# A change to a kernel

A Trainium2 kernel in raw Bass for eight cores. Each change is traced through the code before it is run; then its result is given, and at the end why.

## The inputs

From the reference program:

~~~python
kernel_name = 'mk_seq_postln_d1_jaxref_1024_1cb6d5'
def setup_inputs(seed: int = 0):
    np.random.seed(seed)
    _w = jnp.asarray
    def _L0_attn_setup():
        import jax, jax.numpy as jnp
        import numpy as np
        NUM_HEADS = 16
        key = jax.random.key(seed)
        kx, kq, kk, kv = jax.random.split(key, 4)
        N, S, D = (2, 4096, 1024)
        scale = 1.0 / np.sqrt(D)
        x = jax.random.normal(kx, (N, S, D), dtype=jnp.float32)
        Wq = jax.random.normal(kq, (D, D), dtype=jnp.float32) * scale
        Wk = jax.random.normal(kk, (D, D), dtype=jnp.float32) * scale
        Wv = jax.random.normal(kv, (D, D), dtype=jnp.float32) * scale
        return {'x': x, 'Wq': Wq, 'Wk': Wk, 'Wv': Wv}
    _L0_attn_in = _L0_attn_setup()
    def _L0_ffn_setup():
        import jax, jax.numpy as jnp
        import numpy as np
        HIDDEN = 1024
        NUM_EXPERTS = 16
        TOP_K = 6
        EPS = 1e-10
        key = jax.random.key(seed)
        k1, k2, k3, k4 = jax.random.split(key, 4)
        tokens = jax.random.normal(k1, (4, 2048, HIDDEN), dtype=jnp.float32)
        bound = 1.0 / np.sqrt(HIDDEN)
        router_w = jax.random.uniform(k2, (NUM_EXPERTS, HIDDEN), jnp.float32, -bound, bound)
        router_b = jax.random.uniform(k3, (NUM_EXPERTS,), jnp.float32, -bound, bound)
        expert_w = jax.random.normal(k4, (NUM_EXPERTS, HIDDEN, HIDDEN), dtype=jnp.float32) / np.sqrt(HIDDEN)
        return {'tokens': tokens, 'router_w': router_w, 'router_b': router_b, 'expert_w': expert_w}
    _L0_ffn_in = _L0_ffn_setup()
    _d = {
        "L0_attn_x": _L0_attn_in["x"],
        "L0_attn_Wq": _L0_attn_in["Wq"],
        "L0_attn_Wk": _L0_attn_in["Wk"],
        "L0_attn_Wv": _L0_attn_in["Wv"],
        "L0_ffn_router_w": _L0_ffn_in["router_w"],
        "L0_ffn_router_b": _L0_ffn_in["router_b"],
        "L0_ffn_expert_w": _L0_ffn_in["expert_w"],
    }
    _x0 = _d["L0_attn_x"]
    _d["L0_attn_x"] = jax.random.normal(jax.random.fold_in(jax.random.key(seed), 1), (4, 4096, 1024), dtype=_x0.dtype)
    del _x0
    return _d
~~~

## The kernel

This version passes the check below.

~~~python
import numpy as np
import ml_dtypes
import concourse.bass as bass
import concourse.mybir as mybir
from concourse.bass_utils import run_bass_kernel_spmd
dt = mybir.dt
AF = mybir.ActivationFunctionType
ALU = mybir.AluOpType
AX = mybir.AxisListType
BF16 = ml_dtypes.bfloat16
D = 1024
SQ = 4096
TOK = 2048
NE = 16
CH = 8
NPAIR = 8
NSEC = SQ // 512
NKC = SQ // 128
NQB = TOK // 256
NT = TOK // 128
WPB = NKC // 2
LEAD = 3
NWIN = NPAIR * NQB * WPB
EPS_LN = 1e-5
EPS_MOE = 1e-10
ABSENT = 256.0
SLOTS = 64
NPE = NE // 2
NU = NPE * NT
VW = 66
RING = 6
class Line:
    def __init__(self, sem):
        self.sem = sem
        self.n = 0
        self.fns = []
        self.passed = {}
    def do(self, fn):
        self.fns.append(fn)
    def tick(self, fn):
        self.n += 1
        self.fns.append(lambda e: fn(e).then_inc(self.sem, 1))
        return (self.sem, self.n)
    def wait(self, token):
        if token is None:
            return
        sem, v = token
        if self.passed.get(id(sem), 0) >= v:
            return
        self.passed[id(sem)] = v
        self.fns.append(lambda e: e.wait_ge(sem, v))
def build():
    nc = bass.Bass("TRN2", target_bir_lowering=False)
    d_xs = nc.dram_tensor("xs", [NSEC, 128, 4096], dt.float32, kind="ExternalInput").ap()
    d_xtm = nc.dram_tensor("xtm", [TOK, D], dt.float32, kind="ExternalInput").ap()
    d_wp = nc.dram_tensor("wp", [NPAIR, 128, 3072], dt.float32, kind="ExternalInput").ap()
    d_rw = nc.dram_tensor("rw", [128, CH * NE], dt.float32, kind="ExternalInput").ap()
    d_rb = nc.dram_tensor("rb", [128, 2 * NE], dt.float32, kind="ExternalInput").ap()
    d_ew = nc.dram_tensor("ew", [NE, 128, CH * D], dt.float32, kind="ExternalInput").ap()
    d_cb = nc.dram_tensor("cb", [128, 384], dt.bfloat16, kind="ExternalInput").ap()
    d_ci = nc.dram_tensor("ci", [128, 144], dt.float32, kind="ExternalInput").ap()
    d_y = nc.dram_tensor("y", [TOK, D], dt.float32, kind="ExternalOutput").ap()
    cms = []
    def alloc(name, shape, dtype, psum=False):
        cm = nc.psum_tensor(name, shape, dtype) if psum else nc.sbuf_tensor(name, shape, dtype)
        cms.append(cm)
        return cm.__enter__()
    def mksem(name):
        cm = nc.semaphore(name)
        cms.append(cm)
        return cm.__enter__()
    CB = alloc("s_CB", [128, 384], dt.bfloat16)
    CI = alloc("s_CI", [128, 144], dt.float32)
    idb, before, ones = CB[:, 0:128], CB[:, 128:256], CB[:, 256:384]
    rwb = alloc("s_rwb", [128, CH * NE], dt.bfloat16)
    rb2 = alloc("s_rb2", [128, 2 * NE], dt.float32)
    XT = alloc("s_XT", [128, NSEC * 4096], dt.bfloat16)
    ACC = alloc("s_ACC", [128, NT * D], dt.float32)
    KV = alloc("s_KV", [128, 2 * (SQ + NKC * 2 * VW + TOK)], dt.bfloat16)
    WP = alloc("s_WP", [128, 2 * 3072], dt.bfloat16)
    PR = alloc("s_PR", [128, RING * 1024], dt.bfloat16)
    X1B = alloc("s_X1B", [128, 2 * D], dt.bfloat16)
    OB = alloc("s_OB", [128, 264], dt.float32)
    TMP = alloc("s_TMP", [128, 256], dt.float32)
    RZ = alloc("s_RZ", [128, 4], dt.float32)
    GT = alloc("s_GT", [128, NT * NE], dt.float32)
    RK = alloc("s_RK", [128, NT * NE], dt.float32)
    CNT = alloc("s_CNT", [1, NT * NE], dt.float32)
    G3 = alloc("s_G3", [128, NT * NE * 3], dt.bfloat16)
    SB = alloc("s_SB", [128, 2 * NE], dt.bfloat16)
    GR = alloc("s_GR", [128, 2 * NE], dt.float32)
    GS = alloc("s_GS", [128, 4], dt.float32)
    OGS = alloc("s_OGS", [128, 1], dt.float32)
    FLG = alloc("s_FLG", [1, 2 * NPE], dt.int32)
    EP2 = alloc("s_EP2", [128, NT], dt.float32)
    ST = alloc("s_ST", [128, 12], dt.float32)
    MV = alloc("s_MV", [128, NT * 2], dt.float32)
    LV = alloc("s_LV", [128, NT], dt.float32)
    RS = alloc("s_RS", [128, NT], dt.float32)
    LG = alloc("s_LG", [128, 32], dt.float32)
    EX = alloc("s_EX", [128, 32], dt.float32)
    SL = alloc("s_SL", [128, 32], dt.float32)
    M8 = alloc("s_M8", [128, 16], dt.float32)
    SM = alloc("s_SM", [128, 20], dt.float32)
    PS = alloc("s_PS", [128, 4096], dt.float32, psum=True)
    def bank(i, w=512):
        return PS[:, i * 512: i * 512 + w]
    def kt_buf(c):
        return KV[:, (c % 2) * SQ: (c % 2 + 1) * SQ]
    VOFF = 2 * SQ
    VSZ = NKC * 2 * VW
    def v_buf(c):
        return KV[:, VOFF + (c % 2) * VSZ: VOFF + (c % 2 + 1) * VSZ]
    QOFF = VOFF + 2 * VSZ
    def q_buf(c):
        return KV[:, QOFF + (c % 2) * TOK: QOFF + (c % 2 + 1) * TOK]
    def w_buf(c, m):
        o = (c % 2) * 3072 + m * 1024
        return WP[:, o: o + 1024]
    def xsec(s):
        return XT[:, s * 4096: (s + 1) * 4096]
    def acc(t, lo=0, hi=D):
        return ACC[:, t * D + lo: t * D + hi]
    EWB = [XT[:, 16384:24576], XT[:, 24576:32768], KV[:, 0:8192], KV[:, 8192:16384]]
    gC = mksem("gC")
    gK = mksem("gK")
    gX = [mksem(f"gX{s}") for s in range(NSEC)]
    gW = [mksem("gW0"), mksem("gW1")]
    gE = [mksem(f"gE{i}") for i in range(4)]
    yA = [mksem(f"yA{i}") for i in range(NQB)]
    yO = mksem("yO")
    T = Line(mksem("tS"))
    V = Line(mksem("vS"))
    S = Line(mksem("sS"))
    G = Line(mksem("pS"))
    Y = Line(mksem("yS"))
    def load(line, dst, src, sem):
        line.do(lambda e: e.dma_start(out=dst, in_=src).then_inc(sem, 16))
    def vdrain():
        V.do(lambda v: v.drain())
    w_tok = {}
    x_tok = {}
    def load_w(c, gate=None):
        G.wait(gate)
        load(G, WP[:, (c % 2) * 3072: (c % 2 + 1) * 3072], d_wp[c], gW[c % 2])
        for m in range(3):
            w_tok[(c, m)] = (gW[c % 2], 16 * (c // 2 + 1))
    load(G, WP[:, 0:1024], d_wp[0][:, 0:1024], gK)
    w_tok[(0, 0)] = (gK, 16)
    for s in range(NSEC):
        load(G, xsec(s), d_xs[s], gX[s])
        x_tok[s] = (gX[s], 16)
        if s == 0:
            load(G, WP[:, 1024:3072], d_wp[0][:, 1024:3072], gW[0])
            w_tok[(0, 1)] = w_tok[(0, 2)] = (gW[0], 16)
    load_w(1)
    load(G, rwb[:, :], d_rw, gC)
    load(G, CB[:, :], d_cb, gC)
    load(G, CI[:, :], d_ci, gC)
    load(G, rb2[:, :], d_rb, gC)
    const_tok = (gC, 64)
    x0_tok = {}
    Y.wait(x_tok[NSEC - 2])
    for t in range(NT):
        load(Y, acc(t), d_xtm[t * 128:(t + 1) * 128, :], yA[t // 2])
        x0_tok[t // 2] = (yA[t // 2], 32)
    V.do(lambda v: v.memset(KV[:, VOFF:VOFF + 2 * VSZ], 1.0))
    vdrain()
    free = {b: [] for b in range(8)}
    fill_banks = [[7, 2, 3]]
    fu = [0]
    k_tok, q_tok, v_tok = {}, {}, {}
    unfinished = [False]
    def claim(b):
        for tok in free[b]:
            T.wait(tok)
    def fill_bank():
        b = fill_banks[0][fu[0] % len(fill_banks[0])]
        fu[0] += 1
        claim(b)
        return b
    def unit_kq(c, s, m):
        b = fill_bank()
        T.wait(w_tok[(c, m)])
        T.wait(x_tok[s])
        for dc in range(CH):
            def mm(t, dc=dc):
                return t.matmul(bank(b), w_buf(c, m)[:, dc * 128:(dc + 1) * 128],
                                xsec(s)[:, dc * 512:(dc + 1) * 512],
                                start=(dc == 0), stop=(dc == CH - 1))
            unfinished[0] = dc < CH - 1
            if dc < CH - 1:
                T.do(mm)
            else:
                done = T.tick(mm)
            if dc < CH - 1:
                yield 1
        V.wait(done)
        dst = (kt_buf(c) if m == 0 else q_buf(c))[:, s * 512:(s + 1) * 512]
        tok = V.tick(lambda v: v.tensor_copy(dst, bank(b)))
        free[b] = [tok]
        (k_tok if m == 0 else q_tok)[(c, s)] = tok
        yield 1
    def unit_v(c, s):
        b = fill_bank()
        T.wait(w_tok[(c, 2)])
        T.wait(x_tok[s])
        for tt in range(4):
            for dc in range(CH):
                def mm(t, dc=dc, tt=tt):
                    return t.matmul(
                        PS[:, b * 512 + tt * 128: b * 512 + (tt + 1) * 128],
                        xsec(s)[:, dc * 512 + tt * 128: dc * 512 + (tt + 1) * 128],
                        w_buf(c, 2)[:, dc * 128:(dc + 1) * 128],
                        start=(dc == 0), stop=(dc == CH - 1))
                if (tt, dc) != (3, CH - 1):
                    T.do(mm)
                else:
                    done = T.tick(mm)
                unfinished[0] = (tt, dc) != (3, CH - 1)
                if dc % 4 == 3 and unfinished[0]:
                    yield 1
        V.wait(done)
        dst = v_buf(c).rearrange("p (k h w) -> p k h w", h=2, w=VW)[:, s * 4:(s + 1) * 4, :, 0:64]
        src = bank(b).rearrange("p (k h w) -> p k h w", h=2, w=64)
        tok = V.tick(lambda v: v.tensor_copy(dst, src))
        free[b] = [tok]
        v_tok[(c, s)] = tok
        yield 1
    def run(unit):
        for _ in unit:
            pass
    act = {}
    pending = []
    def fill(steps):
        while steps > 0:
            if not pending:
                break
            if next(pending[0], None) is None:
                pending.pop(0)
                continue
            steps -= 1
            if not unfinished[0]:
                break
    def next_up(units):
        i = 1 if unfinished[0] else 0
        pending[i:i] = units
    def settle():
        while unfinished[0]:
            next(pending[0])
    def need(table, key):
        while key not in table:
            if next(pending[0], None) is None:
                pending.pop(0)
        return table[key]
    order = [(0, qb, 4 * s + 2 * k) for s in range(NSEC) for qb in range(LEAD) for k in range(2)]
    order += [(c, qb, 2 * w) for c in range(NPAIR) for qb in range(NQB) for w in range(WPB)
              if c > 0 or qb >= LEAD]
    NLEAD = LEAD * WPB
    def slot_of(n):
        return n % 2 if n < NLEAD + 2 else (n - NLEAD - 2) % 3
    def acc_bank(c, qb):
        return (6, 4, 5)[qb] if c == 0 and qb < LEAD else 6
    def scores(n):
        c, qb, kc = order[n]
        i = slot_of(n)
        claim(2 * i)
        claim(2 * i + 1)
        T.wait(need(k_tok, (c, kc // 4)))
        T.wait(need(q_tok, (c, qb // 2)))
        for k in range(2):
            for h in range(2):
                def mm(t, h=h, k=k):
                    rows = slice(h * 64, (h + 1) * 64)
                    o = (2 * i + h) * 512 + k * 256
                    return t.matmul(PS[:, o:o + 256],
                                    kt_buf(c)[rows, (kc + k) * 128:(kc + k + 1) * 128],
                                    q_buf(c)[rows, qb * 256:(qb + 1) * 256],
                                    start=True, stop=True, tile_position=(h * 64, 0))
                if (k, h) == (1, 1):
                    done = T.tick(mm)
                else:
                    T.do(mm)
        S.wait(done)
        act[n] = S.tick(lambda s: s.activation(
            PR[:, (n % RING) * 1024:(n % RING + 1) * 1024],
            PS[:, i * 1024:(i + 1) * 1024], AF.Exp, bias=-3.0, scale=0.125))
        free[2 * i] = free[2 * i + 1] = [act[n]]
    def values(n):
        c, qb, kc = order[n]
        T.wait(act[n])
        T.wait(need(v_tok, (c, kc // 4)))
        ab = acc_bank(c, qb)
        if kc == 0:
            claim(ab)
        for k in range(2):
            for h in range(2):
                for q in range(2):
                    def mm(t, h=h, q=q, k=k):
                        o = ab * 512 + (h * 2 + q) * VW
                        p = (n % RING) * 1024 + h * 512 + k * 256 + q * 128
                        v0 = ((kc + k) * 2 + h) * VW
                        return t.matmul(PS[:, o:o + 65], PR[:, p:p + 128],
                                        v_buf(c)[:, v0:v0 + 65],
                                        start=(kc + k == 0 and h == 0 and q == 0),
                                        stop=(kc + k == NKC - 1), skip_group_check=True)
                    if kc + k == NKC - 1 and h == 1 and q == 1:
                        epilogue(c, qb, T.tick(mm))
                    else:
                        T.do(mm)
    epi_tok = {}
    def epilogue(c, qb, done):
        ob = OB[:, :]
        vdrain()
        V.wait(done)
        ab = acc_bank(c, qb)
        tok = V.tick(lambda v: v.tensor_copy(
            ob.rearrange("p (g w) -> p g w", w=VW)[:, :, 0:65],
            bank(ab, 264).rearrange("p (g w) -> p g w", w=VW)[:, :, 0:65]))
        free[ab] = [tok]
        epi_tok[(c, qb)] = tok
        V.wait(x0_tok[qb])
        o = ob.rearrange("p (h q w) -> p h q w", h=2, w=VW)
        rz = RZ[:, :].rearrange("p (h q) -> p h q", h=2)
        tmp = TMP[:, :].rearrange("p (h q w) -> p h q w", h=2, w=64)
        a = ACC[:, qb * 2 * D:(qb + 1) * 2 * D].rearrange("p (q w) -> p q w", q=2)
        vdrain()
        V.do(lambda v: v.reciprocal(rz, o[:, :, :, 64]))
        vdrain()
        for h in range(2):
            V.do(lambda v, h=h: v.tensor_tensor(
                tmp[:, h], o[:, h, :, 0:64],
                rz[:, h].unsqueeze(2).to_broadcast([128, 2, 64]), ALU.mult))
        vdrain()
        for h in range(2):
            lo = (2 * c + h) * 64
            V.do(lambda v, h=h, lo=lo: v.tensor_tensor(
                a[:, :, lo:lo + 64], tmp[:, h], a[:, :, lo:lo + 64], ALU.add))
    x1_tok, x1t_tok, gate_tok, mv_tok, rs_tok = {}, {}, {}, {}, {}
    def mv(t, k):
        return MV[:, t * 2 + k: t * 2 + k + 1]
    def stats(t):
        vdrain()
        for k in range(2):
            V.do(lambda v, k=k: v.bn_stats(ST[:, k * 6:(k + 1) * 6], acc(t, k * 512, (k + 1) * 512)))
        vdrain()
        mv_tok[t] = V.tick(lambda v: v.bn_aggr(MV[:, t * 2: t * 2 + 2], ST[:, :]))
    def rstd(t, n):
        S.wait(mv_tok[t + n - 1])
        var = MV[:, t * 2:(t + n) * 2].rearrange("p (i k) -> p i k", k=2)[:, :, 1]
        S.do(lambda s: s.activation(LV[:, t:t + n], var, AF.Ln, bias=eps_ap[:, :], scale=1.0))
        S.do(lambda s: s.drain())
        tok = S.tick(lambda s: s.activation(RS[:, t:t + n], LV[:, t:t + n], AF.Exp,
                                            bias=0.0, scale=-0.5))
        for i in range(n):
            rs_tok[t + i] = tok
    eps_ap = alloc("s_eps", [128, 1], dt.float32)
    V.do(lambda v: v.memset(eps_ap[:, :], EPS_LN))
    def x1b(t):
        return XT[:, t * D:(t + 1) * D]
    def x1t(t):
        return X1B[:, (t % 2) * D:(t % 2 + 1) * D]
    def normal1(t):
        V.wait(rs_tok[t])
        V.do(lambda v: v.tensor_scalar(x1b(t), acc(t), mv(t, 0), RS[:, t:t + 1],
                                       ALU.subtract, ALU.mult))
        x1_tok[t] = V.tick(lambda v: v.tensor_scalar(acc(t), acc(t), mv(t, 0), RS[:, t:t + 1],
                                                     ALU.subtract, ALU.mult))
    def turn1(t, half):
        T.wait(x1_tok[t])
        T.wait(const_tok)
        b = fill_bank()
        for cc in range(4):
            def mm(t_, cc=cc):
                d0 = (half * 4 + cc) * 128
                return t_.matmul(PS[:, b * 512 + cc * 128: b * 512 + (cc + 1) * 128],
                                 x1b(t)[:, d0:d0 + 128], idb, start=True, stop=True)
            if cc < 3:
                T.do(mm)
            else:
                done = T.tick(mm)
        unfinished[0] = False
        V.wait(done)
        dst = x1t(t)[:, half * 512:(half + 1) * 512]
        x1t_tok[t] = V.tick(lambda v: v.tensor_copy(dst, bank(b)))
        free[b] = [x1t_tok[t]]
        yield 1
    lg_tok = {}
    ex_tok = {}
    later = {}
    step = [0]
    def at(m, fn):
        later.setdefault(m, []).append(fn)
    def logits(qb):
        b = fill_bank()
        T.wait(x1t_tok[qb * 2 + 1])
        for i in range(2):
            t = qb * 2 + i
            for dc in range(CH):
                def mm(t_, t=t, i=i, dc=dc):
                    return t_.matmul(PS[:, b * 512 + i * NE: b * 512 + (i + 1) * NE],
                                     x1t(t)[:, dc * 128:(dc + 1) * 128],
                                     rwb[:, dc * NE:(dc + 1) * NE],
                                     start=(dc == 0), stop=(dc == CH - 1))
                if (i, dc) != (1, CH - 1):
                    T.do(mm)
                else:
                    done = T.tick(mm)
        V.wait(done)
        V.wait(const_tok)
        V.wait(ex_tok[qb - 1] if qb else None)
        assert qb == 0 or qb - 1 in gate_tok
        free[b] = [V.tick(lambda v: v.tensor_tensor(LG[:, :], bank(b, 2 * NE), rb2[:, :], ALU.add))]
        l3 = LG[:, :].rearrange("p (i e) -> p i e", i=2)
        vdrain()
        V.do(lambda v: v.reduce_max(SM[:, 0:2], l3, axis=AX.X))
        vdrain()
        lg_tok[qb] = V.tick(lambda v: v.tensor_tensor(
            l3, l3, SM[:, 0:2].unsqueeze(2).to_broadcast([128, 2, NE]), ALU.subtract))
        pieces = gating(qb)
        at(step[0] + 2, lambda: router_exp(qb))
        for k in range(4):
            at(step[0] + 3 + k, lambda: next(pieces))
        at(step[0] + 7, lambda: next_up([ranks(qb)]))
        yield 1
    def router_exp(qb):
        S.wait(lg_tok[qb])
        ex_tok[qb] = S.tick(lambda s: s.activation(EX[:, :], LG[:, :], AF.Exp, bias=0.0, scale=1.0))
    def gating(qb):
        V.wait(ex_tok[qb])
        e3 = EX[:, :].rearrange("p (i e) -> p i e", i=2)
        s3 = SL[:, :].rearrange("p (i e) -> p i e", i=2)
        m3 = M8[:, :].rearrange("p (i k) -> p i k", i=2)
        def sm(k):
            return SM[:, k * 2:(k + 1) * 2]
        def wide(ap):
            return ap.unsqueeze(2).to_broadcast([128, 2, NE])
        V.do(lambda v: v.reduce_sum(sm(1), e3, axis=AX.X))
        for i in range(2):
            V.do(lambda v, i=i: v.max(M8[:, i * 8:(i + 1) * 8], EX[:, i * NE:(i + 1) * NE]))
        vdrain()
        yield
        V.do(lambda v: v.reciprocal(sm(2), sm(1)))
        V.do(lambda v: v.reduce_sum(sm(3), m3[:, :, 0:6], axis=AX.X))
        V.do(lambda v: v.tensor_tensor(s3, e3, m3[:, :, 5:6].to_broadcast([128, 2, NE]), ALU.is_ge))
        vdrain()
        V.do(lambda v: v.tensor_tensor(sm(4), sm(3), sm(2), ALU.mult))
        vdrain()
        V.do(lambda v: v.tensor_scalar(sm(5), sm(4), EPS_MOE, None, ALU.add))
        vdrain()
        V.do(lambda v: v.reciprocal(sm(6), sm(5)))
        vdrain()
        V.do(lambda v: v.tensor_tensor(sm(7), sm(4), sm(6), ALU.mult))
        V.do(lambda v: v.tensor_tensor(sm(8), sm(2), sm(6), ALU.mult))
        vdrain()
        yield
        V.do(lambda v: v.tensor_scalar(EP2[:, qb * 2:(qb + 1) * 2], sm(7), EPS_MOE, None, ALU.mult))
        V.do(lambda v: v.tensor_scalar(sm(9), sm(7), EPS_MOE, None, ALU.max))
        vdrain()
        V.do(lambda v: v.reciprocal(sm(1), sm(9)))
        vdrain()
        V.do(lambda v: v.tensor_tensor(sm(3), sm(8), sm(1), ALU.mult))
        vdrain()
        V.do(lambda v: v.tensor_tensor(e3, e3, wide(sm(3)), ALU.mult))
        vdrain()
        g3 = GT[:, qb * 32:(qb + 1) * 32].rearrange("p (i e) -> p i e", i=2)
        V.do(lambda v: v.tensor_tensor(g3, s3, e3, ALU.mult))
        V.do(lambda v: v.tensor_copy(SB[:, :], SL[:, :]))
        yield
        vdrain()
        g = GT[:, qb * 32:(qb + 1) * 32]
        parts = G3[:, qb * 96:(qb + 1) * 96].rearrange("p (e k) -> p e k", k=3)
        V.do(lambda v: v.tensor_copy(parts[:, :, 0], g))
        vdrain()
        V.do(lambda v: v.tensor_tensor(GR[:, :], g, parts[:, :, 0], ALU.subtract))
        vdrain()
        V.do(lambda v: v.tensor_copy(parts[:, :, 1], GR[:, :]))
        vdrain()
        V.do(lambda v: v.tensor_tensor(GR[:, :], GR[:, :], parts[:, :, 1], ALU.subtract))
        vdrain()
        gate_tok[qb] = V.tick(lambda v: v.tensor_copy(parts[:, :, 2], GR[:, :]))
        vdrain()
        yield
    rank_tok = {}
    def ranks(qb):
        T.wait(gate_tok[qb])
        b = fill_bank()
        T.do(lambda t: t.matmul(bank(b, 32), before, SB[:, :], start=True, stop=True))
        done = T.tick(lambda t: t.matmul(PS[:, b * 512 + 32:b * 512 + 64], ones, SB[:, :],
                                         start=True, stop=True))
        unfinished[0] = False
        V.wait(done)
        V.do(lambda v: v.scalar_tensor_tensor(RK[:, qb * 32:(qb + 1) * 32], SL[:, :], -ABSENT,
                                              bank(b, 32), ALU.mult, ALU.add))
        rank_tok[qb] = V.tick(lambda v: v.tensor_copy(
            CNT[:, qb * 32:(qb + 1) * 32], PS[0:1, b * 512 + 32:b * 512 + 64]))
        free[b] = [rank_tok[qb]]
        vdrain()
        if qb == NQB - 1:
            at(step[0] + 2, flags)
        yield 1
    e_tok, eps_tok = {}, {}
    p_tok, pt_tok, gs_tok, xs_tok, e_end, hi_tok, lo_tok, sc_tok = ({} for _ in range(8))
    YB, GB, OB2, MB = (0, 1, 2), 4, (3, 6), 7
    def load_e(e, gates=()):
        for gate in gates:
            G.wait(gate)
        load(G, EWB[e % 4], d_ew[e], gE[e % 4])
        e_tok[e] = (gE[e % 4], 16 * (e // 4 + 1))
    def put(u):
        return WP[:, 4096 + (u % 3) * 128: 4096 + (u % 3 + 1) * 128]
    def xs(u):
        return WP[:, (u % 3) * 1024:(u % 3 + 1) * 1024]
    def pts(u):
        return PR[:, 4096 + (u % 4) * 128: 4096 + (u % 4 + 1) * 128]
    def hi(u):
        return PR[:, (u % 2) * 1024:(u % 2 + 1) * 1024]
    def lo(u):
        return PR[:, 2048 + (u % 2) * 1024: 2048 + (u % 2 + 1) * 1024]
    OXS, OPUT, OPT = WP[:, 3072:4096], WP[:, 4480:4608], PR[:, 4608:4736]
    OX, OG3 = WP[:, 4608:5632], WP[:, 5632:5638]
    def put_op(v, dst, rank, first):
        return v.tensor_tensor(
            dst.rearrange("p (i s) -> p i s", i=2),
            CI[:, first:first + SLOTS].unsqueeze(1).to_broadcast([128, 2, SLOTS]),
            rank.unsqueeze(2).to_broadcast([128, 2, SLOTS]),
            ALU.is_equal)
    def turn_mms(gates, m):
        o = MB * 512
        mms = []
        for i in range(2):
            c = slice(i * 64, (i + 1) * 64)
            mms.append(lambda t_, c=c, i=i: t_.matmul(
                PS[c, o:o + 128], m[:, c], idb, start=True, stop=True, tile_position=(0, i * 64)))
        for i in range(2):
            c = slice(i * 64, (i + 1) * 64)
            mms.append(lambda t_, c=c, i=i: t_.matmul(
                PS[c, o + 128:o + 131], m[:, c], gates[:, i * 3:(i + 1) * 3], start=True, stop=True,
                tile_position=(0, i * 64)))
        return mms
    def gather_mms(x, m):
        mms = []
        for dc in range(CH):
            for i in range(2):
                def mm(t_, dc=dc, i=i):
                    o = GB * 512 + dc * 128
                    return t_.matmul(PS[i * 64:(i + 1) * 64, o:o + 128],
                                     x[:, dc * 128 + i * 64: dc * 128 + (i + 1) * 64], m,
                                     start=True, stop=True, tile_position=(0, i * 64))
                mms.append(mm)
        return mms
    def expert_mms(p, jh, b, x):
        mms = []
        for dc in range(CH):
            for i in range(2):
                def mm(t_, dc=dc, i=i):
                    w = EWB[(2 * p + i) % 4]
                    return t_.matmul(PS[i * 64:(i + 1) * 64, b * 512:(b + 1) * 512],
                                     x[:, dc * 128 + i * 64: dc * 128 + (i + 1) * 64],
                                     w[:, dc * D + jh * 512: dc * D + (jh + 1) * 512],
                                     start=(dc == 0), stop=(dc == CH - 1),
                                     tile_position=(0, i * 64))
                mms.append(mm)
        return mms
    def back_mms(jh, m, high, low):
        mms = []
        for k, y in enumerate((high, low)):
            for i in range(2):
                def mm(t_, k=k, y=y, i=i):
                    return t_.matmul(PS[i * 64:(i + 1) * 64, OB2[jh] * 512:(OB2[jh] + 1) * 512],
                                     m[:, i * 64:(i + 1) * 64], y[:, jh * 512:(jh + 1) * 512],
                                     start=(k == 0), stop=(k == 1), tile_position=(0, i * 64))
                mms.append(mm)
        return mms
    def all_mms(mms):
        for mm in mms[:-1]:
            T.do(mm)
        return T.tick(mms[-1])
    seq = ([(0, t) for t in range(12)] + [(1, t) for t in range(8)]
           + [(0, t) for t in range(12, NT)] + [(1, t) for t in range(8, NT)]
           + [(p, t) for p in range(2, NPE) for t in range(NT)])
    def place(u):
        p, t = seq[u]
        V.wait(rank_tok[t // 2])
        V.wait(const_tok)
        V.wait(xs_tok.get(u - 3))
        p_tok[u] = V.tick(lambda v: put_op(
            v, put(u), RK[:, t * NE + 2 * p: t * NE + 2 * p + 2], 0))
    def gather(u):
        p, t = seq[u]
        T.wait(p_tok[u])
        T.wait(const_tok)
        claim(MB)
        done = all_mms(turn_mms(G3[:, (t * NE + 2 * p) * 3:(t * NE + 2 * p + 2) * 3], put(u)))
        S.wait(done)
        S.wait(sc_tok.get((u - 4, 1)))
        pt_tok[u] = S.tick(lambda s: s.activation(pts(u), bank(MB, 128), AF.Copy, bias=0.0, scale=1.0))
        V.wait(pt_tok[u])
        V.wait(hi_tok.get((u - 4, 1)))
        gs_tok[u] = V.tick(lambda v: v.reduce_sum(
            GS[:, u % 4:u % 4 + 1], PS[:, MB * 512 + 128: MB * 512 + 131], axis=AX.X))
        free[MB] = [gs_tok[u]]
        claim(GB)
        claim(GB + 1)
        done = all_mms(gather_mms(x1b(t), put(u)))
        S.wait(done)
        S.wait(e_end.get(u - 3))
        xs_tok[u] = S.tick(lambda s: s.activation(xs(u), PS[:, GB * 512: GB * 512 + 1024], AF.Copy,
                                                  bias=0.0, scale=1.0))
        free[GB] = free[GB + 1] = [xs_tok[u]]
    def run_expert(u):
        p, t = seq[u]
        T.wait(xs_tok[u])
        T.wait(e_tok[2 * p])
        T.wait(e_tok[2 * p + 1])
        for jh in range(2):
            b = YB[(2 * u + jh) % 3]
            h = slice(jh * 512, (jh + 1) * 512)
            claim(b)
            done = e_end[u] = all_mms(expert_mms(p, jh, b, xs(u)))
            S.wait(done)
            S.wait(gs_tok[u])
            S.wait(sc_tok.get((u - 2, 1)))
            hi_tok[(u, jh)] = S.tick(lambda s, h=h, b=b: s.activation(
                hi(u)[:, h], bank(b), AF.Copy, bias=0.0, scale=GS[:, u % 4:u % 4 + 1]))
            V.wait(hi_tok[(u, jh)])
            V.wait(sc_tok.get((u - 2, 1)))
            lo_tok[(u, jh)] = V.tick(lambda v, h=h, b=b: v.scalar_tensor_tensor(
                lo(u)[:, h], bank(b), GS[:, u % 4:u % 4 + 1], hi(u)[:, h], ALU.mult, ALU.subtract))
            free[b] = [lo_tok[(u, jh)]]
    def put_back(u):
        p, t = seq[u]
        T.wait(pt_tok[u])
        for jh in range(2):
            T.wait(lo_tok[(u, jh)])
            claim(OB2[jh])
            sc_tok[(u, jh)] = all_mms(back_mms(jh, pts(u), hi(u), lo(u)))
            V.wait(sc_tok[(u, jh)])
            V.wait(eps_tok.get(t))
            a = acc(t, jh * 512, (jh + 1) * 512)
            tok = V.tick(lambda v, a=a, jh=jh: v.tensor_tensor(a, bank(OB2[jh]), a, ALU.add))
            free[OB2[jh]] = [tok]
        if p == 0:
            S.wait(tok)
            eps_tok[t] = S.tick(lambda s: s.activation(acc(t), acc(t), AF.Identity,
                                                       bias=EP2[:, t:t + 1], scale=1.0))
    flag_tok = []
    def flags():
        cnt = CNT[:, :].rearrange("o (t p i) -> o p t i", t=NT, i=2)
        def row(ap):
            return ap.rearrange("o (p t) -> o p t", t=NT)
        mx, over, bits = TMP[0:1, 0:NU], OB[0:1, 0:NU], OB[0:1, NU:2 * NU]
        V.do(lambda v: v.tensor_reduce(row(mx), cnt, axis=AX.X, op=ALU.max))
        vdrain()
        V.do(lambda v: v.tensor_scalar(over, mx, SLOTS + 0.5, None, ALU.is_gt))
        vdrain()
        V.do(lambda v: v.reduce_sum(EX[0:1, 0:NPE], row(over), axis=AX.X))
        V.do(lambda v: v.tensor_tensor(
            row(bits), row(over), CI[0:1, 128:128 + NT].unsqueeze(1).to_broadcast([1, NPE, NT]),
            ALU.mult))
        vdrain()
        V.do(lambda v: v.reduce_sum(EX[0:1, NPE:2 * NPE], row(bits), axis=AX.X))
        vdrain()
        flag_tok.append(V.tick(lambda v: v.tensor_copy(FLG[:, :], EX[0:1, 0:2 * NPE])))
    oT, oV, oS, oE, oP, oA = (mksem(n) for n in ("oT", "oV", "oS", "oE", "oP", "oA"))
    many_reg, tile_reg = {}, []
    def spill(p, u):
        h0, l0 = hi(u + 1), lo(u + 1)
        weights = [e_tok[2 * p], e_tok[2 * p + 1]]
        banks_free = [tok for b in range(8) for tok in free[b]]
        back = sc_tok[(u - 1, 1)]
        for line in (T, V, S):
            line.wait(flag_tok[0])
        def many(e):
            if id(e) not in many_reg:
                many_reg[id(e)] = e.alloc_register(f"many{len(many_reg)}")
            e.reg_load(many_reg[id(e)], FLG[0:1, p:p + 1])
            return many_reg[id(e)]
        def tensor(e):
            n = many(e)
            with e.If_ne(n, 0):
                for sem, v in banks_free + weights:
                    e.wait_ge(sem, v)
                with e.Fori(0, n):
                    e.wait_ge(oV, 1)
                    for mm in turn_mms(OG3, OPUT) + gather_mms(OX, OPUT):
                        ins = mm(e)
                    ins.then_inc(oT, 1)
                    e.wait_ge(oS, 1)
                    for mm in expert_mms(p, 0, YB[0], OXS) + expert_mms(p, 1, YB[1], OXS):
                        ins = mm(e)
                    ins.then_inc(oT, 1)
                    e.wait_ge(oV, 3)
                    for mm in back_mms(0, OPT, h0, l0) + back_mms(1, OPT, h0, l0):
                        ins = mm(e)
                    ins.then_inc(oT, 1)
                    e.wait_ge(oV, 4)
                    e.sem_inc(oE, 1)
                    e.wait_ge(oP, 1)
                    e.sem_clear(oP)
        def vector(e):
            n = many(e)
            with e.If_ne(n, 0):
                e.drain()
                if not tile_reg:
                    tile_reg.extend([e.alloc_register("tiles"), e.alloc_register("tile")])
                e.reg_load(tile_reg[0], FLG[0:1, NPE + p:NPE + p + 1])
                for t in range(NT):
                    e.reg_alu(tile_reg[1], tile_reg[0], 1 << t, ALU.bitwise_and)
                    with e.If_ne(tile_reg[1], 0):
                        one_tile(e, t)
        def one_tile(e, t):
            e.tensor_copy(OX, x1b(t))
            e.tensor_copy(OG3, G3[:, (t * NE + 2 * p) * 3:(t * NE + 2 * p + 2) * 3])
            put_op(e, OPUT, RK[:, t * NE + 2 * p: t * NE + 2 * p + 2], SLOTS).then_inc(oV, 1)
            e.wait_ge(oS, 1)
            e.reduce_sum(OGS[:, :], PS[:, MB * 512 + 128: MB * 512 + 131],
                         axis=AX.X).then_inc(oV, 1)
            e.wait_ge(oS, 2)
            for jh in range(2):
                h = slice(jh * 512, (jh + 1) * 512)
                ins = e.scalar_tensor_tensor(l0[:, h], bank(YB[jh]), OGS[:, :], h0[:, h],
                                             ALU.mult, ALU.subtract)
            ins.then_inc(oV, 1)
            e.wait_ge(oT, 3)
            for jh in range(2):
                a = acc(t, jh * 512, (jh + 1) * 512)
                ins = e.tensor_tensor(a, bank(OB2[jh]), a, ALU.add)
            ins.then_inc(oV, 1)
            e.wait_ge(oE, 2)
            for sem in (oT, oV, oS, oE):
                e.sem_clear(sem)
            e.sem_inc(oP, 1)
            e.sem_inc(oA, 1)
        def scalar(e):
            n = many(e)
            with e.If_ne(n, 0):
                e.wait_ge(*back)
                with e.Fori(0, n):
                    e.wait_ge(oT, 1)
                    e.activation(OPT, bank(MB, 128), AF.Copy, bias=0.0, scale=1.0)
                    e.activation(OXS, PS[:, GB * 512: GB * 512 + 1024], AF.Copy, bias=0.0,
                                 scale=1.0).then_inc(oS, 1)
                    e.wait_ge(oT, 2)
                    e.wait_ge(oV, 2)
                    for jh in range(2):
                        h = slice(jh * 512, (jh + 1) * 512)
                        ins = e.activation(h0[:, h], bank(YB[jh]), AF.Copy, bias=0.0,
                                           scale=OGS[:, :])
                    ins.then_inc(oS, 1)
                    e.wait_ge(oV, 4)
                    e.sem_inc(oE, 1)
                    e.wait_ge(oA, 1)
                    e.sem_clear(oA)
        T.do(tensor)
        V.do(vector)
        S.do(scalar)
    def normal2(t):
        line = G if t < NT - 2 else V
        line.wait(rs_tok[t])
        Y.wait(line.tick(lambda e: e.tensor_scalar(acc(t), acc(t), mv(t, 0), RS[:, t:t + 1],
                                                   ALU.subtract, ALU.mult)))
        load(Y, d_y[t * 128:(t + 1) * 128, :], acc(t), yO)
    def proj_units(c):
        return [u for s in range(NSEC) for u in
                ([unit_kq(c, s, 0), unit_v(c, s)] + ([unit_kq(c, s, 1)] if s < NQB // 2 else []))]
    per_pair = NQB * WPB
    last0 = (NPAIR - 1) * per_pair
    for qb in range(NQB):
        base = (last0 + (qb + 1) * WPB) // 2 + 2
        for i in range(2):
            t = qb * 2 + i
            at(base + i, lambda t=t: stats(t))
            at(base + 4 + i, lambda t=t: normal1(t))
        at(base + 3, lambda qb=qb: rstd(qb * 2, 2))
        at(base + 7, lambda qb=qb: pending.extend(
            [turn1(qb * 2 + i, half) for i in range(2) for half in range(2)] + [logits(qb)]))
    pending.extend([unit_kq(0, 0, 0), unit_kq(0, 0, 1), unit_v(0, 0), unit_kq(0, 1, 0),
                    unit_v(0, 1), unit_kq(0, 1, 1)])
    pending.extend(u for s in range(2, NSEC) for u in (unit_kq(0, s, 0), unit_v(0, s)))
    pending.extend(unit_kq(0, s, 1) for s in range(2, NQB // 2))
    for _ in range(3):
        run(pending.pop(0))
    fill_banks[0] = [7]
    todo = []
    for m in range(NWIN // 2):
        step[0] = m
        n = 2 * m
        c = n // per_pair
        r = n % per_pair
        if n == NLEAD:
            pending.extend(proj_units(1))
        if r == 4 and 0 < c < NPAIR - 1:
            pending.extend(proj_units(c + 1))
        for k in range(2):
            scores(n + k)
            todo.append(n + k)
        ended = False
        while todo and todo[0] <= n - 2:
            c_, qb_, kc_ = order[todo[0]]
            if ended and kc_ == 0:
                break
            ended = kc_ == NKC - 2
            values(todo.pop(0))
        fill(8 if n < NLEAD else 4 if c == 0 else 3)
        if m == NWIN // 2 - 4:
            for u in range(3):
                place(u)
        for fn in later.pop(m, []):
            fn()
        if r == per_pair // 2 and c + 2 < NPAIR:
            assert (c, NSEC - 1) in v_tok and (c, NQB // 2 - 1) in q_tok
            load_w(c + 2, (T.sem, T.n))
        if n == last0 - 2:
            while pending:
                run(pending.pop(0))
            load_e(0, [(T.sem, T.n)])
            load_e(1)
    gather(0)
    while todo:
        values(todo.pop(0))
    att_end = (T.sem, T.n)
    load_e(2, [att_end])
    load_e(3)
    settle()
    gather(1)
    at_end = {p: max(u for u in range(NU) if seq[u][0] == p) for p in range(NPE)}
    for u in range(NU):
        p, t = seq[u]
        run_expert(u)
        if u + 2 < NU:
            gather(u + 2)
        if u + 3 < NU:
            place(u + 3)
        if p == NPE - 1 and t > 1:
            stats(t - 2)
        if u > 0:
            put_back(u - 1)
        if p == NPE - 1 and t > 2:
            rstd(t - 3, 1)
            normal2(t - 3)
        for k in range(2):
            step[0] = NWIN // 2 + 2 * u + k
            for fn in later.pop(step[0], []):
                fn()
        if pending:
            run(pending.pop(0))
        if u == at_end[p] and p < NPE - 1:
            spill(p, u)
            if p == NPE - 2:
                spill(p + 1, u)
        for q in range(NPE - 2):
            if u == at_end[q] + 1:
                for i in range(2):
                    load_e(2 * q + 4 + i, [e_end[u]])
    put_back(NU - 1)
    for t in (NT - 3, NT - 2, NT - 1):
        if t > NT - 3:
            stats(t)
        rstd(t, 1)
        normal2(t)
    Y.wait((yO, 16 * NT))
    G.wait((yO, 16 * NT))
    with nc.Block() as block:
        @block.sync
        def _(e):
            for fn in Y.fns:
                fn(e)
        @block.gpsimd
        def _(e):
            for fn in G.fns:
                fn(e)
        @block.tensor
        def _(e):
            for fn in T.fns:
                fn(e)
        @block.vector
        def _(e):
            for fn in V.fns:
                fn(e)
        @block.scalar
        def _(e):
            for fn in S.fns:
                fn(e)
    for cm in cms[::-1]:
        cm.__exit__(None, None, None)
    return nc
_NC = None
def kernel(L0_attn_x, L0_attn_Wq, L0_attn_Wk, L0_attn_Wv,
           L0_ffn_router_w, L0_ffn_router_b, L0_ffn_expert_w):
    global _NC
    x = np.ascontiguousarray(np.asarray(L0_attn_x, dtype=np.float32))
    def by_pair(w):
        wt = np.asarray(w, np.float32).T.reshape(CH, 128, NPAIR, 128)
        return wt.transpose(2, 1, 0, 3)
    wp = np.ascontiguousarray(np.stack(
        [by_pair(L0_attn_Wk), by_pair(L0_attn_Wq), by_pair(L0_attn_Wv)], axis=2
    ).reshape(NPAIR, 128, 3072))
    rw = np.ascontiguousarray(np.asarray(L0_ffn_router_w, np.float32).T.reshape(
        CH, 128, NE).transpose(1, 0, 2).reshape(128, CH * NE))
    rb = np.ascontiguousarray(np.broadcast_to(
        np.tile(np.asarray(L0_ffn_router_b, np.float32), 2), (128, 2 * NE)))
    ew = np.ascontiguousarray(np.asarray(L0_ffn_expert_w, np.float32).reshape(
        NE, CH, 128, D).transpose(0, 2, 1, 3).reshape(NE, 128, CH * D))
    cb = np.concatenate([np.eye(128), np.triu(np.ones((128, 128)), 1), np.ones((128, 128))],
                        axis=1).astype(BF16)
    ci = np.ascontiguousarray(np.broadcast_to(np.concatenate(
        [np.arange(128) - ABSENT, 2.0 ** np.arange(NT)]).astype(np.float32), (128, 144)))
    in_maps = []
    for core in range(8):
        n, h = core // 2, core % 2
        own = x[n, h * TOK:(h + 1) * TOK]
        other = x[n, (1 - h) * TOK:(2 - h) * TOK]
        xa = np.concatenate([own, other], axis=0).reshape(NSEC, 512, CH, 128)
        in_maps.append({
            "xs": np.ascontiguousarray(xa.transpose(0, 3, 2, 1).reshape(NSEC, 128, 4096)),
            "xtm": np.ascontiguousarray(own),
            "wp": wp, "rw": rw, "rb": rb, "ew": ew, "cb": cb, "ci": ci,
        })
    if _NC is None:
        _NC = build()
    res = run_bass_kernel_spmd(_NC, in_maps, core_ids=list(range(8)))
    out = np.concatenate([r["y"] for r in res.results], axis=0)
    return out.reshape(4, SQ, D)
~~~

## The check

Each version is built for the chip and then run in the instruction-level simulator with its race detector on. The run must end, and the outputs must be finite and agree with the reference within bounds. A version can fail by a data race, a semaphore race, a deadlock, NaN or inf, wrong values, a read of memory that it has not written, or a refusal by the build. The simulator fills memory that was never written with NaN and refuses most reads of bytes that still belong to an earlier tile.

## Change 1, to the kernel above

~~~diff
--- before.py
+++ after.py
@@ -662,71 +662,98 @@
         V.do(lambda v: v.reduce_sum(EX[0:1, NPE:2 * NPE], row(bits), axis=AX.X))
         vdrain()
         flag_tok.append(V.tick(lambda v: v.tensor_copy(FLG[:, :], EX[0:1, 0:2 * NPE])))
-    oT, oV, oS, oE, oP, oA = (mksem(n) for n in ("oT", "oV", "oS", "oE", "oP", "oA"))
-    many_reg, tile_reg = {}, []
+    oT, oV, oS, oG, oC, oE, oP, oA = (
+        mksem(n) for n in ("oT", "oV", "oS", "oG", "oC", "oE", "oP", "oA"))
+    V.do(lambda v: v.sem_inc(oP, 1))
+    V.do(lambda v: v.sem_inc(oA, 1))
+    many_reg, tile_reg = {}, {}
     def spill(p, u):
         h0, l0 = hi(u + 1), lo(u + 1)
-        weights = [e_tok[2 * p], e_tok[2 * p + 1]]
-        banks_free = [tok for b in range(8) for tok in free[b]]
+        latest = {}
+        for sem, v in ([tok for b in range(8) for tok in free[b]] + [e_tok[2 * p], e_tok[2 * p + 1]]):
+            latest[id(sem)] = (sem, max(v, latest.get(id(sem), (sem, 0))[1]))
+        ready = list(latest.values())
         back = sc_tok[(u - 1, 1)]
-        for line in (T, V, S):
+        for line in (T, V, S, G):
             line.wait(flag_tok[0])
         def many(e):
             if id(e) not in many_reg:
                 many_reg[id(e)] = e.alloc_register(f"many{len(many_reg)}")
             e.reg_load(many_reg[id(e)], FLG[0:1, p:p + 1])
             return many_reg[id(e)]
+        def tiles(e, work):
+            if id(e) not in tile_reg:
+                k = len(tile_reg)
+                tile_reg[id(e)] = (e.alloc_register(f"tiles{k}"), e.alloc_register(f"tile{k}"))
+            word, part = tile_reg[id(e)]
+            e.reg_load(word, FLG[0:1, NPE + p:NPE + p + 1])
+            def among(t0, t1):
+                e.reg_alu(part, word, (1 << t1) - (1 << t0), ALU.bitwise_and)
+                with e.If_ne(part, 0):
+                    if t1 - t0 == 1:
+                        work(e, t0)
+                    else:
+                        among(t0, (t0 + t1) // 2)
+                        among((t0 + t1) // 2, t1)
+            among(0, NT // 2)
+            among(NT // 2, NT)
+        def gpsimd(e):
+            n = many(e)
+            with e.If_ne(n, 0):
+                tiles(e, take_tile)
+        def take_tile(e, t):
+            e.tensor_copy(OX, x1b(t))
+            e.tensor_copy(OG3, G3[:, (t * NE + 2 * p) * 3:(t * NE + 2 * p + 2) * 3])
+            for i in range(2):
+                col = t * NE + 2 * p + i
+                ins = e.tensor_scalar(OPUT[:, i * SLOTS:(i + 1) * SLOTS], CI[:, SLOTS:2 * SLOTS],
+                                      RK[:, col:col + 1], None, ALU.is_equal)
+            ins.then_inc(oG, 1)
+            e.wait_ge(oC, 1)
+            e.sem_clear(oC)
         def tensor(e):
             n = many(e)
             with e.If_ne(n, 0):
-                for sem, v in banks_free + weights:
+                for sem, v in ready:
                     e.wait_ge(sem, v)
                 with e.Fori(0, n):
-                    e.wait_ge(oV, 1)
-                    for mm in turn_mms(OG3, OPUT) + gather_mms(OX, OPUT):
+                    e.wait_ge(oP, 1)
+                    e.sem_clear(oP)
+                    e.wait_ge(oG, 1)
+                    e.sem_clear(oG)
+                    for mm in gather_mms(OX, OPUT) + turn_mms(OG3, OPUT):
                         ins = mm(e)
                     ins.then_inc(oT, 1)
                     e.wait_ge(oS, 1)
-                    for mm in expert_mms(p, 0, YB[0], OXS) + expert_mms(p, 1, YB[1], OXS):
-                        ins = mm(e)
-                    ins.then_inc(oT, 1)
-                    e.wait_ge(oV, 3)
-                    for mm in back_mms(0, OPT, h0, l0) + back_mms(1, OPT, h0, l0):
-                        ins = mm(e)
-                    ins.then_inc(oT, 1)
-                    e.wait_ge(oV, 4)
+                    e.sem_inc(oC, 1)
+                    for jh in range(2):
+                        for mm in expert_mms(p, jh, YB[jh], OXS):
+                            ins = mm(e)
+                        ins.then_inc(oT, 1)
+                    for jh in range(2):
+                        e.wait_ge(oV, 2 + jh)
+                        for mm in back_mms(jh, OPT, h0, l0):
+                            ins = mm(e)
+                        ins.then_inc(oT, 1)
                     e.sem_inc(oE, 1)
-                    e.wait_ge(oP, 1)
-                    e.sem_clear(oP)
         def vector(e):
             n = many(e)
             with e.If_ne(n, 0):
-                e.drain()
-                if not tile_reg:
-                    tile_reg.extend([e.alloc_register("tiles"), e.alloc_register("tile")])
-                e.reg_load(tile_reg[0], FLG[0:1, NPE + p:NPE + p + 1])
-                for t in range(NT):
-                    e.reg_alu(tile_reg[1], tile_reg[0], 1 << t, ALU.bitwise_and)
-                    with e.If_ne(tile_reg[1], 0):
-                        one_tile(e, t)
+                tiles(e, one_tile)
         def one_tile(e, t):
-            e.tensor_copy(OX, x1b(t))
-            e.tensor_copy(OG3, G3[:, (t * NE + 2 * p) * 3:(t * NE + 2 * p + 2) * 3])
-            put_op(e, OPUT, RK[:, t * NE + 2 * p: t * NE + 2 * p + 2], SLOTS).then_inc(oV, 1)
             e.wait_ge(oS, 1)
             e.reduce_sum(OGS[:, :], PS[:, MB * 512 + 128: MB * 512 + 131],
                          axis=AX.X).then_inc(oV, 1)
-            e.wait_ge(oS, 2)
             for jh in range(2):
+                e.wait_ge(oS, 2 + jh)
                 h = slice(jh * 512, (jh + 1) * 512)
-                ins = e.scalar_tensor_tensor(l0[:, h], bank(YB[jh]), OGS[:, :], h0[:, h],
-                                             ALU.mult, ALU.subtract)
-            ins.then_inc(oV, 1)
-            e.wait_ge(oT, 3)
+                e.scalar_tensor_tensor(l0[:, h], bank(YB[jh]), OGS[:, :], h0[:, h],
+                                       ALU.mult, ALU.subtract).then_inc(oV, 1)
             for jh in range(2):
+                e.wait_ge(oT, 4 + jh)
                 a = acc(t, jh * 512, (jh + 1) * 512)
-                ins = e.tensor_tensor(a, bank(OB2[jh]), a, ALU.add)
-            ins.then_inc(oV, 1)
+                e.tensor_tensor(a, bank(OB2[jh]), a, ALU.add)
+            e.drain()
             e.wait_ge(oE, 2)
             for sem in (oT, oV, oS, oE):
                 e.sem_clear(sem)
@@ -737,24 +764,26 @@
             with e.If_ne(n, 0):
                 e.wait_ge(*back)
                 with e.Fori(0, n):
-                    e.wait_ge(oT, 1)
-                    e.activation(OPT, bank(MB, 128), AF.Copy, bias=0.0, scale=1.0)
-                    e.activation(OXS, PS[:, GB * 512: GB * 512 + 1024], AF.Copy, bias=0.0,
-                                 scale=1.0).then_inc(oS, 1)
-                    e.wait_ge(oT, 2)
-                    e.wait_ge(oV, 2)
-                    for jh in range(2):
-                        h = slice(jh * 512, (jh + 1) * 512)
-                        ins = e.activation(h0[:, h], bank(YB[jh]), AF.Copy, bias=0.0,
-                                           scale=OGS[:, :])
-                    ins.then_inc(oS, 1)
-                    e.wait_ge(oV, 4)
-                    e.sem_inc(oE, 1)
+                    e.activation(LG[0:1, 0:1], EX[0:1, 0:1], AF.Copy, bias=0.0, scale=1.0)
                     e.wait_ge(oA, 1)
                     e.sem_clear(oA)
+                    e.wait_ge(oT, 1)
+                    e.activation(OXS, PS[:, GB * 512: GB * 512 + 1024], AF.Copy, bias=0.0, scale=1.0)
+                    e.activation(OPT, bank(MB, 128), AF.Copy, bias=0.0, scale=1.0).then_inc(oS, 1)
+                    e.wait_ge(oV, 1)
+                    for jh in range(2):
+                        e.wait_ge(oT, 2 + jh)
+                        h = slice(jh * 512, (jh + 1) * 512)
+                        e.activation(h0[:, h], bank(YB[jh]), AF.Copy, bias=0.0,
+                                     scale=OGS[:, :]).then_inc(oS, 1)
+                    e.sem_inc(oE, 1)
+        G.do(gpsimd)
         T.do(tensor)
         V.do(vector)
         S.do(scalar)
+        added = V.tick(lambda v: v.drain())
+        for b in OB2:
+            free[b] = free[b] + [added]
     def normal2(t):
         line = G if t < NT - 2 else V
         line.wait(rs_tok[t])
~~~

### Trace

1. The diff in order.
   - Semaphores: `oG`, `oC` are added. V raises `oP` and `oA` once, early. `tile_reg` becomes per engine.
   - `ready` replaces `banks_free + weights`, with one maximum per semaphore. G also waits on `flag_tok`.
   - `tiles` finds set bits by halving. New `gpsimd`/`take_tile` writes OX, OG3 and OPUT in WP 4480:5638.
   - `tensor`: waits on oP and oG, gathers before turning, raises oC, and gives one oT per half (1 to 5).
   - `vector`: the leading drain and the three staging ops go. It now gives oV 1 to 3, and a drain precedes the clears.
   - `scalar`: a dummy activation EX to LG, a wait on oA at the front, and oS 1 to 3.
   - `added`: a V drain tick appended to `free[3]` and `free[6]`.

2. Does this path run? Six of 16 experts gives a mean of 48 tokens per 128-token tile, with deviation near 5.5. Counts above 64 are about three deviations out, over 256 cells per core on eight cores. It must be taken as live.

3. Do the tile counts agree? T and S loop `n = FLG[p]`; V and G walk the bits in `FLG[NPE+p]`. `among(0, 8)` masks 0xFF, `among(8, 16)` masks 0xFF00, and leaf 15 masks 0x8000. `part` is recomputed from `word` on each entry, so overwriting it in the first half does not spoil the second. Order is 0 to 15 on both engines. Counts and order match.

4. First tile. oP=1 and oA=1 from V's early increments. G writes OX, OG3, OPUT and sets oG=1. T passes oP, clears it, passes oG, clears it, issues 16 gather and 4 turn matmuls, and sets oT=1. S, past oA, copies to OXS and OPT: oS=1. V reduces MB: oV=1. T raises oC and issues the experts: oT=2, 3. S writes h0 halves: oS=2, 3. V writes l0 halves: oV=2, 3. T runs the put-back halves: oT=4, 5. V waits for 4 and 5 and adds. oE receives one from T and one from S. No wait closes a cycle.

5. Are the clears ordered? V clears oT, oV, oS, oE after oT>=5 and oE>=2. T's oE follows its waits on oS 1 and oV 2, 3. S's follows oT 1, 2, 3 and oV 1, and V itself saw oS 3. Both next users need oP or oA, raised after the clears. A middle tile therefore starts from zeros. T clears oP and oA is cleared by S before each gives oE, and V raises them again only after both. The last tile leaves both at one, which is what the next `spill` expects.

6. oG and oC: G's next oG increment follows its wait on oC, and T raised oC after clearing oG. T's next oC increment follows the next oG, which G gives after clearing oC. Each wait has a single increment that can meet it.

7. May G overwrite OX while T reads it? T raises oC with a sequencer-only increment, which is not a completion signal per the Trainium skill's PSUM page. Before it stands `e.wait_ge(oS, 1)`. S gives that after oT>=1, attached to the last turn matmul, and matmuls complete in program order. The reads of OX, OG3 and OPUT are over.

8. G's own data. `ins.then_inc(oG, 1)` sits only on the second `tensor_scalar`. The GPSIMD page says consecutive Pool instructions are no barrier between cores, yet completion needs all eight cores, each in its own order. No Pool op here reads another's output. x1b, G3 and RK were finished by V before `flag_tok`; CI is covered through V's wait on `const_tok`. WP's old pair-7 weights were read before `att_end`, on which G waited. All operands are SBUF, and `tensor_scalar` with a [P,1] scalar matches one RK column per expert. Column values 64..127 minus 256 are the former ones.

9. Does removing V's leading drain expose acc(t)? The last V write is put_back(u-1). Its token is in `free[OB2]`, hence in `ready` after the maximum. T waits on it before oT=1, S follows with oS=1, and V adds later, so completion is known. For p=0, S's `eps` write of acc(14) precedes S's oS=1 on a strict FIFO. Tiles shared by spills 6 and 7 are separated by V's new drain.

10. OGS is read by V as a pointer scalar with no drain between: the Vector page warns such reads are stale. V first waits on oS>=2, and S gave that after oV>=1, the reduction's own completion.

11. Banks. V reads 0 while T writes 1 or S reads 1; T writes 3 after oV=2 while V may read 1; V reads 3 while T writes 6. MB is read by V after S finished with it. No two engines share a bank.

12. T leaves its last trip without awaiting the adds. Static `put_back(u)` writes banks 3 and 6: `claim` sees `added`, an increment on a drain that follows them. Run_expert reuses 0 to 2, whose reads ended with oV=3, awaited by T. MB reads ended with oV=1, GB reads with oS=1.

13. S leaves early too. Could it overwrite h0 = hi(u+1) while spill put-backs read it? run_expert(u+1) makes S wait on `e_end[u+1]`, issued by T behind those put-backs and completing in order. V's lo(u+1) follows hi_tok. OPT and OXS are rewritten only after oA, hence after oT=5.

14. The dummy activation reads EX[0:1,0:1], written in `flags`, and writes LG, whose last use precedes `flag_tok`. Later trips are ordered through oA. It touches nothing live.

15. Can G's blocking starve weights? Spill p needs e_tok[2p], and loads 2q+4 are issued at at_end[q]+1, ahead of its G block; experts 14 and 15 are issued long before spill(7). Overwriting loads wait on e_end of a unit T reaches after the spill. No deadlock.

16. Nothing found stands. The riskiest access is V's late read of banks 3 and 6 and its acc add after T and S have moved on; `added = V.tick(lambda v: v.drain())` closes the banks. Residual doubt lies in control flow on G and an increment on a drain, on which the code gives no further evidence. The forecast is a pass.

Verdict before the run: it passes the check (chance of passing: 85 in 100).

### Result

The version passed the check. It also gave the right result on a Trainium2 chip.

## Why change 1 passed

A near version failed with a data race:

~~~text
PsumBankConflict: PSUM bank conflict (core 0): Activation READ(s_PS) and the earlier DVE READ(s_PS) both use PSUM bank 7, partitions 0-31, and nothing orders them: the earlier instruction is DVE instruction #1180 and engine Activation is only synchronized with DVE instructions through #1179.
Prior Instruction I-31293 : DVE TensorReduce out=[dt.float32@s_OGS_set:[[1, 128], [1, 1]]] in=[dt.float32@s_PS_set+3712:[[4096, 128], [1, 3]]] op=AluOpType.add axis=AxisListType.X  update:S[oV]++1
[cut]
~~~

From that version to this one:

~~~diff
--- before.py
+++ after.py
@@ -742,5 +742,5 @@
                 tiles(e, one_tile)
         def one_tile(e, t):
-            e.wait_ge(oT, 1)
+            e.wait_ge(oS, 1)
             e.reduce_sum(OGS[:, :], PS[:, MB * 512 + 128: MB * 512 + 131],
                          axis=AX.X).then_inc(oV, 1)
~~~

The access that the near version broke is on bank 7, `MB`, which has two readers on different engines: Activation copies `bank(MB, 128)` into `OPT`, and DVE reduces columns 128 to 130 into `OGS`. The PSUM page says that two engines reading one bank and quadrant at once collide, even in disjoint columns. Here `one_tile` opens with `e.wait_ge(oS, 1)`, and the change puts `then_inc(oS, 1)` on the `OPT` activation itself, so bank 7 is released before DVE reads it. The passing kernel had the same wait; its increment sat on the `OXS` copy behind the `OPT` copy in the same strict FIFO.

The near version waited on `oT` reaching 1 instead. The last turn matmul satisfies that wait for Activation and DVE alike, so nothing ordered their reads. The message names this pair: a DVE TensorReduce from `s_PS` at offset 3712 into `s_OGS` (3712 = 7 * 512 + 128), raising `oV`, and an Activation read of bank 7.

The rest of the handshake also closes. DVE clears `oT`, `oV`, `oS` and `oE` after both `oE` increments and only then raises `oP` and `oA`. Since the tensor engine no longer waits for the adds, `added`, a tick on a DVE drain joined to `free[b]` for banks 3 and 6, holds back later claims.

The trace in hindsight. The forecast was right. Steps 4 and 11 decided it: step 4 sets `oS=1` after the `OPT` copy and has DVE reduce `MB` next, and step 11 concludes "MB is read by V after S finished with it". Step 11 does not quote the wait, and step 16 ranks the bank 3 and 6 accesses as riskiest, while the near run failed on bank 7.
One claim is false. Step 14: "Later trips are ordered through `oA`". The dummy activation stands before `e.wait_ge(oA, 1)`, so that wait does not order its own trip's write to `LG`; Activation's wait on `oV` in the trip before, raised by DVE after its wait on `oS`, orders it behind the earlier write, and it is still harmless.
The doubt in step 16 about an increment on a drain is answered by the PSUM page, which recommends it as a barrier. The passing runs bear out the control flow on Pool for this input.

To carry over. When a handshake between engines is split or reordered, list every reader of each PSUM bank, not only its writer. Two engines released by the same matmul increment may not both read the same quadrant of that bank, even in disjoint columns, unless one waits on an increment that follows the other's read.
